# A change to a kernel

A Trainium2 kernel in raw Bass for eight cores. Each change is traced through the code before it is run; then its result is given, and at the end why.

## The inputs

From the reference program:

~~~python
kernel_name = 'mk_decoder_preln_d2_seqx_r8_a4bdd4'
~~~

The reference program's inputs, by name, type and shape, before any split over the cores:

~~~text
x: float32 [128, 64, 128]
ctx_1024: float32 [128, 64, 128]
mask_BxSxS2_ff0: float32 [128, 64, 64]
L0_attn_Wq: float32 [128, 128]
L0_attn_bq: float32 [128]
L0_attn_Wk: float32 [128, 128]
L0_attn_bk: float32 [128]
L0_attn_Wv: float32 [128, 128]
L0_attn_bv: float32 [128]
L0_attn_Wo: float32 [128, 128]
L0_attn_bo: float32 [128]
L0_attn_phase: float32 [16, 3]
L0_attn_threshold: float32 []
L0_attn_temperature: float32 []
L0_ffn_gate_w: float32 [8, 128]
L0_ffn_gate_b: float32 [8]
L0_ffn_w1: float32 [8, 256, 128]
L0_ffn_b1: float32 [8, 256]
L0_ffn_w3: float32 [8, 256, 128]
L0_ffn_b3: float32 [8, 256]
L0_ffn_w2: float32 [8, 128, 128]
L0_ffn_b2: float32 [8, 128]
L0_ffn_sw1: float32 [256, 128]
L0_ffn_sb1: float32 [256]
L0_ffn_sw3: float32 [256, 128]
L0_ffn_sb3: float32 [256]
L0_ffn_sw2: float32 [128, 128]
L0_ffn_sb2: float32 [128]
L1_attn_basis_w: float32 [64, 128]
L1_attn_core: float32 [64, 64]
L1_attn_head_residual: float32 [16, 64, 64]
L1_attn_v_w: float32 [128, 128]
L1_attn_v_b: float32 [128]
L1_attn_o_w: float32 [128, 128]
L1_attn_o_b: float32 [128]
L1_xattn_ln_g: float32 [128]
L1_xattn_ln_b: float32 [128]
L1_xattn_cln_g: float32 [128]
L1_xattn_cln_b: float32 [128]
L1_xattn_Wq: float32 [128, 1024]
L1_xattn_Wkv: float32 [128, 128]
L1_xattn_Wout: float32 [1024, 128]
L1_xattn_W1: float32 [128, 1024]
L1_xattn_W2: float32 [512, 128]
L1_ffn_w12: float32 [8, 512, 128]
L1_ffn_w3: float32 [8, 128, 256]
L1_ffn_gate_w: float32 [8, 128]
~~~

## The kernel

This version passes the check below. Parts that the changes do not touch are left out, as marked.

~~~python
import math
from contextlib import ExitStack, contextmanager
import concourse.bass as bass
from concourse import mybir
F32 = mybir.dt.float32
F32R = mybir.dt.float32r
ALU = mybir.AluOpType
ACT = mybir.ActivationFunctionType
AX = mybir.AxisListType
CORES = 8
WHOLE_BATCH, S, D = 128, 64, 128
B = WHOLE_BATCH // CORES
TOK = B * S
P = 128
TILE = 2 * S
NT = TOK // TILE
# ... lines 17 to 33 left out
def phase(nc, name):
    taken = []
    with ExitStack() as ctx:
# ... lines 37 to 39 left out
        def sems(*parts):
            return [sem(part) for part in parts]
# ... lines 42 to 47 left out
        yield sb, ps, sem, sems, open_block
# ... lines 49 to 54 left out
    def then(instruction, before=False):
# ... lines 56 to 74 left out
def layer_norm(sb, sems, name, n, twice=False):
# ... lines 76 to 78 left out
    stats_done, moments_done, inverting, shift_done, power_set, apart_dve, apart_pool = sems(*(
        f"{name}_{x}" for x in ("stats_done", "moments_done", "inverting", "shift_done", "power_set", "apart_dve", "apart_pool")))
# ... lines 81 to 84 left out
    def measure(dve, rows, i):
# ... lines 86 to 89 left out
        apart(dve, apart_dve)
# ... lines 91 to 93 left out
    def invert(pool, i):
        at = slice(i * n, (i + 1) * n)
        start, then = chain_of(pool, inverting, STEPS, apart_pool)
        start(i)
        pool.wait_ge(moments_done, i + 1)
        apart(pool, apart_pool)
# ... lines 100 to 107 left out
    def invert_first(pool):
        at = slice(0, n)
        start, then = chain_of(pool, inverting, STEPS, apart_pool)
        start(0)
        pool.wait_ge(moments_done, 1)
        apart(pool, apart_pool)
# ... lines 114 to 131 left out
def first_layer(nc, io, kept, early):
    with phase(nc, "one") as (sb, ps, sem, sems, open_block):
        HP, W = H // 2, HD + 1
        E, EX, Y, R, RING, UP_RING = 8, 9, 10, 3, 5, 6
# ... lines 136 to 142 left out
        x, q_all, vblock, scored, e, bias = kept.x, early.q_all, early.vblock, early.scored, early.e, early.bias
# ... lines 144 to 175 left out
        xnT, xnT_high, xnT_low = kept.xnT, kept.xnT_high, kept.xnT_low
        LR = S
        basis, core, core_t = (kept.latent_w[:, n:n + w] for n, w in ((0, D), (D, LR), (D + LR, LR)))
        heads = kept.latent_w[:, D + 2 * LR:].rearrange("r (h s) -> r h s", s=LR)
# ... lines 180 to 183 left out
        bank = ps("bank", [P, 8, ST])
        S_BANK, PT_BANK, O_BANK, T_BANK, Q_BANK, K_BANK = 0, 2, 4, 5, 6, 7
        Y_BANK, R_BANK = Q_BANK, K_BANK
        H_BANK, EXPERT_BANK, FRONT_BANK, C_BANK = 0, 5, 7, O_BANK
        s_ps = bank[:, S_BANK:S_BANK + 2, :].rearrange("p b t -> p (b t)")
        pt_ps = bank[:, PT_BANK:PT_BANK + 2, :].rearrange("p b t -> p (b t)")
        o_ps = bank[:, O_BANK, 0:HP * 2 * W].rearrange("p (h w) -> p h w", w=W)
        norm_set_up, norm_measure, norm_invert, norm_apply, norm_invert_first, norm_shift_first = layer_norm(sb, sems, "ln", JT)
        cross_set_up, cross_measure, cross_invert, cross_apply, *_ = layer_norm(sb, sems, "cln", 1)
        expert_set_up, expert_measure, expert_invert, expert_apply, *_ = layer_norm(sb, sems, "eln", 1)
        next_set_up, next_measure, next_invert, next_apply, *_ = layer_norm(sb, sems, "nln", JT // 2)
        x_in = [sem(f"x_in{s}") for s in range(NT // JT)]
        tpms_in, project_in, down_in, moe_in, ctx_in = sems("tpms_in", "project_in", "down_in", "moe_in", "ctx_in")
        up_in = [sem(f"up_in{g}") for g in range(EX // R)]
        step, angles_done, sines, cleared = sems("step", "angles_done", "sines", "cleared")
        warm_set, warmed, bound_ready, factors_ready, mask_done, bias_ready, xn_dve = sems(
            "warm_set", "warmed", "bound_ready", "factors_ready", "mask_done", "bias_ready", "xn_dve")
        xn_ready, t_done, xnT_ready, q_done, q_ready, k_done, k_ready, v_done, values_dve, values_act, spread_dve, spread_act, \
            spread_pool, bias_scaled = sems(
                "xn_ready", "t_done", "xnT_ready", "q_done", "q_ready", "k_done", "k_ready", "v_done", "values_dve",
                "values_act", "spread_dve", "spread_act", "spread_pool", "bias_scaled")
        s_done, added_bias, topped, shifted_ready, e_ready, pt_done, pt_ready, o_done, inverted, out_ready = sems(
            "s_done", "added_bias", "topped", "shifted_ready", "e_ready", "pt_done", "pt_ready", "o_done", "inverted", "out_ready")
        wide_ready, brow_done, brow_ready, rows_biased, squared, r_ready, r_done, rT_ready, ao_done, aoT_ready, y_done, x1_ready, \
            crossed_ready, multiplied, x2_ready = sems(
                "wide_ready", "brow_done", "brow_ready", "rows_biased", "squared", "r_ready", "r_done", "rT_ready", "ao_done",
                "aoT_ready", "y_done", "x1_ready", "crossed_ready", "multiplied", "x2_ready")
        rows_ready, front_done, front_high, front_ready, front_low, logits_done, route, exped, cw_set, cw_ready, c_done, c_ready = sems(
            "rows_ready", "front_done", "front_high", "front_ready", "front_low", "logits_done", "route", "exped", "cw_set",
            "cw_ready", "c_done", "c_ready")
        up_high_ready, up_low_ready, h_done, first_ready, product_ready, gate_clamped, linear_clamped, gated_ready, hidden_ready, expert_done, weighed_ready, added = sems(
                "up_high_ready", "up_low_ready", "h_done", "first_ready", "product_ready", "gate_clamped", "linear_clamped",
                "gated_ready", "hidden_ready", "expert_done", "weighed_ready", "added")
        next_in, latent_in, latent_step, latent_done, w_high_ready, w_low_ready, next_ready, next_done, next_high, next_rows, next_low, \
# ... lines 218 to 224 stand in the diff
        BY_VECTOR = range(2, JT)
        scale = HD ** -0.5
        BODY, LATER, ADD_LATER = 11, 3, 4
        LOGITS = (BODY, BODY + 5)
        MIX = (BODY + 4, BODY + EX + 4)
        BY_DVE, BY_ACT, BY_POOL = (range(0, 2), range(2, 3), range(0, 2), range(2, 3)), \
            (range(3, 4), range(4, 5), range(3, 4), range(4, 5)), (range(5, 6), range(6, HP), range(5, 6), range(6, HP))
        COMBINE, LATENT, NEXT, ASK = 2, BODY + 9, BODY + EX + ADD_LATER, BODY + 2 * EX
        NEXT_BANK, LATENT_STEPS = FRONT_BANK, 8
        half = lambda s: slice(s * ST, (s + 1) * ST)
        tile = lambda i: slice(i * TILE, (i + 1) * TILE)
        by_head = lambda t: t.rearrange("p (h k) -> p h k", k=S)
        wide = lambda t: t[:, :, None].broadcast_to([P, JT, E])
        late = lambda tick, fn: ((tick, JT + 1, fn), (tick + JT + 2, NT - JT - 1, lambda k: fn(JT + 1 + k)))
        def values_of(s, c):
            copy = slice(c * S, (c + 1) * S)
            products = bank[copy, PT_BANK, :].rearrange("p (t g d) -> p t g d", g=HP, d=HD)
            return vblock[copy, s * B // 2:(s + 1) * B // 2, :, c * W:c * W + HD], products
        def output_of(m):
            s, ei = divmod(m, EX)
            return s * Y + ei + (ei >= BIASED)
        def outputs_with(m):
# ... lines 247 to 257 left out
        def _(sp):
# ... lines 259 to 261 left out
            sp.dma_start(project_w[:, :], io["project_w"][:, :]).then_inc(project_in, 16)
            sp.dma_start(x[:, JT:NT, :], rows[:, JT:NT, :]).then_inc(x_in[1], 16)
            sp.dma_start(kept.latent_w[:, :], io["latent_w"][:, :]).then_inc(latent_in, 16)
            for dst, src in ((r_memory[:, :], io["ctxT"][:, :]), (decay[:, :], io["decay"][:, :])):
                sp.dma_start(dst, src).then_inc(ctx_in, 16)
            for dst, src in ((gate[:, :], io["gate0_T"][:, :]), (not_first[:, :], io["not_first"][:, :]),
                             (gate_b[:, :], io["gate0_b"].partition_broadcast(P)), (up_b[:, :, :], io["up0_b"][:, :, :]),
                             (down_b[0:EX, :], io["down0_b"][:, :])):
                sp.dma_start(dst, src).then_inc(moe_in, 16)
            for g in range(EX // R):
                if g >= UP_RING // R:
                    sp.wait_ge(up_low_ready, (g + 1) * R - UP_RING)
                at = g * R % UP_RING
                sp.dma_start(up[:, at:at + R, :, :], io["up0"][:, g * R:(g + 1) * R, :, :]).then_inc(up_in[g], 16)
            for spread in (spread_dve, spread_act, spread_pool):
                sp.wait_ge(spread, 4)
            sp.dma_start(down, io["down0"][:, :, :]).then_inc(down_in, 16)
            attention_used(sp)
            sp.dma_start(kept.weights[:, :], io["second_w"][:, :]).then_inc(next_in, 16)
        @block.gpsimd
        def _(pool):
            norm_set_up(pool)
# ... lines 284 to 289 stand in the diff
                last = pool.memset(vblock[c * S:(c + 1) * S, :, :, c * W + HD:c * W + W], 1.0)
            last.then_inc(cleared, 1)
            pool.wait_ge(cleared, 2)
            pool.memset(cw[:, :, 0:1], 1 / ALPHA).then_inc(cw_set, 1)
            norm_invert_first(pool)
            norm_invert(pool, 1)
            def spread_keys(step):
                s = step // 2
                pool.wait_ge(k_ready, s + 1)
                apart(pool, apart_pool)
                for h in BY_POOL[step]:
                    last = pool.tensor_scalar(kblock[:, h, half(s)], k_all[:, half(s)], head_mask[:, h:h + 1], 0.0, ALU.mult, ALU.add)
                last.then_inc(spread_pool, 1)
            def shift(i):
                pool.wait_ge(topped, i + 1)
                apart(pool, apart_pool)
                pool.tensor_tensor(by_head(scored[:, i % 2, :]), by_head(scored[:, i % 2, :]),
                                   top[:, i % 2, :, None].broadcast_to([P, H, S]), ALU.subtract).then_inc(shifted_ready, 1)
            def bias_rows(s):
                pool.wait_ge(brow_ready, 1)
                apart(pool, apart_pool)
                pool.wait_ge(xn_ready, s + 1)
                apart(pool, apart_pool)
                if s == 0:
                    pool.wait_ge(xn_dve, 1)
                    apart(pool, apart_pool)
                rows = x[:, s * JT:(s + 1) * JT, :]
                pool.tensor_tensor(rows, rows, brow[:, None, :].broadcast_to([P, JT, D]), ALU.add).then_inc(rows_biased, 1)
            def part_rows(i):
                pool.wait_ge(front_high, i + 1)
                apart(pool, apart_pool)
                pool.wait_ge(front_ready, i + 1)
                apart(pool, apart_pool)
                pool.tensor_tensor(xnT_low[:, tile(i)], xnT[:, tile(i)], xnT_high[:, tile(i)].bitcast(F32), ALU.subtract)\
                    .then_inc(front_low, 1)
            def add(m):
                for n in outputs_with(m):
                    pool.wait_ge(weighed_ready, n + 1)
                    apart(pool, apart_pool)
# ... lines 329 to 331 left out
            sums = kept.sums[:, :].rearrange("p (h s) -> p h s", s=LR)
            mean, by_half = kept.mean[:, :], lambda hf: heads[:, hf * HP:(hf + 1) * HP, :]
# ... lines 334 to 352 left out
            at_ticks(pool, (7 + JT - 1, 1, lambda _: part_rows(JT - 1)), (6, NT, lambda i: expert_invert(pool, i)),
                     (1, 2, lambda k: spread_keys(2 + k)), (0, NT, shift),
                     (4, NT, lambda i: cross_invert(pool, i)), *late(7, lambda i: i == JT - 1 or part_rows(i)),
                     *each((3, 6), bias_rows), (BODY + ADD_LATER, 2 * EX - LAST, add), (NEXT, 2, lambda k: next_invert(pool, k)),
# ... lines 357 to 359 left out
        def _(pe):
# ... lines 361 to 376 left out
            def project(s):
                pe.wait_ge(xnT_ready, s + 1)
                wait(pe, k_ready, s)
                pe.matmul(bank[:, K_BANK, :], wk, xnT0[:, s, :], start=True, stop=True).then_inc(k_done, 1)
                wait(pe, q_ready, s)
                pe.matmul(bank[:, Q_BANK, :], wq, xnT0[:, s, :], start=True, stop=True).then_inc(q_done, 1)
                wait(pe, values_dve, s)
                wait(pe, values_act, s)
                for b in range(B // 2):
                    for c in range(2):
                        last = pe.matmul(bank[c * S:(c + 1) * S, PT_BANK, b * S:(b + 1) * S],
                                         xnT0[:, s, b * S:(b + 1) * S], by_pair(wv)[:, :, c, :], start=True, stop=True, tile_position=(0, c * S))
                last.then_inc(v_done, 1)
            def scores(i):
                if i % JT == 0:
                    s = i // JT
                    pe.wait_ge(q_ready, s + 1)
                    for spread in (spread_dve, spread_act, spread_pool):
                        pe.wait_ge(spread, 2 * (s + 1))
                if i == 0:
                    pe.wait_ge(sines, 2)
                wait(pe, added_bias, i)
                for b in range(2):
                    at = slice(i * TILE + b * S, i * TILE + (b + 1) * S)
                    for hf in range(2):
                        rows = slice(hf * S, (hf + 1) * S)
# ... lines 403 to 408 stand in the diff
                    pe.wait_ge(values_dve, 2)
                    pe.wait_ge(values_act, 2)
                wait(pe, pt_ready, i)
                for g in range(HP):
                    last = pe.transpose(pt_ps[:, g * P:(g + 1) * P], e[:, i % 2, g * P:(g + 1) * P], ident)
                last.then_inc(pt_done, 1)
            def weigh_values(i):
                pe.wait_ge(pt_ready, i + 1)
                if i == 0:
                    pe.wait_ge(cleared, 2)
                    pe.wait_ge(brow_ready, 1)
                wait(pe, out_ready, i)
                for g in range(HP):
                    for b in range(2):
                        last = pe.matmul(bank[b * S:(b + 1) * S, O_BANK, g * 2 * W:(g + 1) * 2 * W],
                                         pt[:, i % 2, g * P + b * S:g * P + (b + 1) * S], vblock[:, 2 * i + b, g, :],
                                         start=True, stop=True, tile_position=(0, b * S))
                last.then_inc(o_done, 1)
            def bias_row(_):
                pe.wait_ge(wide_ready, 1)
                pe.matmul(bank[:, O_BANK, 0:D], bv_wide[:, :], wo, start=True, stop=True).then_inc(brow_done, 1)
            def turn_context(s):
                pe.wait_ge(r_ready, s + 1)
# ... lines 432 to 454 left out
            def gate_logits(s):
                pe.wait_ge(front_ready, (s + 1) * JT)
                pe.wait_ge(moe_in, 5 * 16)
                pe.wait_ge(out_ready, NT)
                wait(pe, c_ready, s)
                for j in range(JT):
                    t = s * JT + j
                    last = pe.matmul(bank[:, C_BANK, j * E:(j + 1) * E], xnT[:, tile(t)], gate[:, :], start=True, stop=True)
                last.then_inc(logits_done, 1)
            def turn_mix(s):
                pe.wait_ge(cw_ready, s + 1)
                for j in range(JT):
                    last = pe.transpose(bank[0:EX, C_BANK, j * P:(j + 1) * P], cw[:, s * JT + j, :], ident)
                last.then_inc(c_done, 1)
            def hidden_products(m):
                s, ei = divmod(m, EX)
                if ei == 0:
                    pe.wait_ge(front_low, (s + 1) * JT)
                if s == 0:
                    pe.wait_ge(up_low_ready, ei + 1)
                if m == 0:
                    pe.wait_ge(added_bias, NT)
                    pe.wait_ge(pt_ready, NT)
                for b in range(4):
# ... lines 479 to 484 stand in the diff
                for n in outputs_with(m):
                    s, y = expert_of(n)
                    if n == 0:
                        pe.wait_ge(aoT_ready, NT)
                        pe.wait_ge(x1_ready, NT)
                        pe.wait_ge(down_in, 16)
                    wait(pe, weighed_ready, n - 1)
                    if y == EX:
                        pe.wait_ge(c_ready, s + 1)
                    else:
                        pe.wait_ge(hidden_ready, m + 1)
                    for j in range(JT):
                        at = slice(j * P, (j + 1) * P)
                        if y == EX:
                            last = pe.matmul(bank[:, EXPERT_BANK + n % 2, at], cwT[0:EX, at], down_b[0:EX, :], start=True, stop=True)
                        else:
                            last = pe.matmul(bank[:, EXPERT_BANK + n % 2, at], hidden[:, m % R, at], down[:, y, :], start=True, stop=True)
                    last.then_inc(expert_done, 1)
            def latent_products(hf):
                pe.wait_ge(latent_step, LATENT_STEPS)
                pe.wait_ge(front_high, NT)
                pe.wait_ge(front_ready, NT)
                wait(pe, w_low_ready, hf)
                pe.matmul(bank[:, NEXT_BANK, :], basis, heads[:, hf * HP:(hf + 1) * HP, :], start=True, stop=False)
                pe.matmul(bank[:, NEXT_BANK, :], basis, core[:, None, :].broadcast_to([LR, HP, LR]), start=False, stop=True).then_inc(latent_done, 1)
            def turn_next(_):
                pe.wait_ge(next_ready, 2)
                pe.wait_ge(w_low_ready, 2)
                for j in range(JT):
                    last = pe.transpose(bank[:, NEXT_BANK, j * P:(j + 1) * P], kept.xn[:, j, :], ident)
                last.then_inc(next_done, 1)
            def ask(n):
                if n == 0:
                    pe.wait_ge(next_low, 1)
                    pe.wait_ge(first_ready, 4 * EX)
                    pe.wait_ge(product_ready, 4 * EX)
                if n >= 4:
                    pe.wait_ge((ask_act, ask_dve)[n % 2], (n - 4) // 2 + 1)
# ... lines 523 to 539 stand in the diff
            def then(instruction):
                count[0] += 1
                instruction.then_inc(step, 1)
                dve.wait_ge(step, count[0])
            row = lambda t: x[:, t, :]
            def reduce_angles():
                MAGIC = 1.5 * 2.0 ** 23
                TURN_HIGH = 6.28125
                TURN_LOW = 2 * math.pi - TURN_HIGH
                dve.wait_ge(tpms_in, 16)
                then(dve.tensor_tensor(angles[:, :, :], phases, quarters[:, :, None].broadcast_to([P, 2, HH]), ALU.add))
                then(dve.tensor_scalar(turns[:, :, :], angles[:, :, :], 1 / (2 * math.pi), MAGIC, ALU.mult, ALU.add))
                then(dve.tensor_scalar(turns[:, :, :], turns[:, :, :], MAGIC, None, ALU.subtract))
                then(dve.scalar_tensor_tensor(out=angles[:, :, :], in0=turns[:, :, :], scalar=-TURN_HIGH, in1=angles[:, :, :],
                                              op0=ALU.mult, op1=ALU.add))
                then(dve.scalar_tensor_tensor(out=angles[:, :, :], in0=turns[:, :, :], scalar=-TURN_LOW, in1=angles[:, :, :],
                                              op0=ALU.mult, op1=ALU.add))
                dve.tensor_scalar(angles[:, :, :], angles[:, :, :], math.pi, -math.pi, ALU.min, ALU.max).then_inc(angles_done, 1)
            def mask_factors():
                dve.wait_ge(sines, 1)
                then(dve.tensor_tensor(pair[:, :], angles[:, 0, :], angles[:, 1, :], ALU.mult))
                dve.tensor_tensor(factors, of_key[:, None, :].broadcast_to([P, HH, S]), pair[:, :, None].broadcast_to([P, HH, S]),
# ... lines 562 to 572 left out
            def values(s):
                dve.wait_ge(cleared, 2)
                dve.wait_ge(v_done, s + 1)
                into, products = values_of(s, 0)
                dve.tensor_copy(into, products).then_inc(values_dve, 1)
# ... lines 578 to 583 left out
            def add_bias(i):
# ... lines 585 to 588 left out
                dve.tensor_tensor(scored[:, i % 2, :], s_ps, bias[:, :], ALU.add).then_inc(added_bias, 1)
                dve.wait_ge(added_bias, i + 1)
                dve.tensor_reduce(top[:, i % 2, :], by_head(scored[:, i % 2, :]), axis=AX.X, op=ALU.max).then_inc(topped, 1)
            def normalise(i):
# ... lines 593 to 595 left out
                dve.tensor_tensor(ao[:, i, :].rearrange("p (h d) -> p h d", d=HD), o_ps[:, :, 0:HD],
                                  inv[:, i % 2, :, None].broadcast_to([P, H, HD]), ALU.mult).then_inc(out_ready, 1)
# ... lines 598 to 621 left out
            start_chain, then_route = chain_of(dve, route, ROUTE, apart_dve)
            def route_scores(s):
                start_chain(s)
                dve.wait_ge(moe_in, 5 * 16)
                logits = bank[:, C_BANK, 0:JT * E].rearrange("p (j e) -> p j e", e=E)
# ... lines 627 to 629 left out
            def route_pick(s):
# ... lines 631 to 635 left out
                then_route(dve.tensor_tensor(biased[:, :, :], score[:, :, :], gate_b[:, None, :].broadcast_to([P, JT, E]), ALU.add),
# ... lines 637 to 640 left out
            def route_mix(s):
                start_chain(s, PICKED)
                second = best[:, :, 1:2].broadcast_to([P, JT, E])
# ... lines 644 to 655 left out
            def products(m):
                ei = m % EX
                for hf in range(2):
# ... lines 659 to 661 left out
                    dve.scalar_tensor_tensor(
                        out=prod[:, m % R, hf, :], in0=bank[:, H_BANK + 2 * hf + 1, :], scalar=up_b[:, ei, 2 * hf + 1:2 * hf + 2],
# ... lines 664 to 677 left out
            def latent_low(hf):
                dve.wait_ge(w_high_ready, hf + 1)
                dve.scalar_tensor_tensor(out=latent_part(kept.w_low, hf), in0=by_latent(bank[:, NEXT_BANK, :]), scalar=LR ** -0.5,
                                         in1=latent_part(kept.w_high, hf).bitcast(F32), op0=ALU.mult, op1=ALU.subtract).then_inc(w_low_ready, 1)
# ... lines 682 to 693 left out
            def queries_next(n):
                dve.wait_ge(ask_done, n + 1)
                dve.tensor_copy(kept.qT[:, n * ST:(n + 1) * ST], bank[:, H_BANK + n % 4, :]).then_inc(ask_dve, 1)
# ... lines 697 to 713 left out
            dve.tensor_copy(bv_wide[:, :], bv.broadcast_to([P, P])).then_inc(wide_ready, 1)
            values(0)
            at_ticks(dve, (4, NT, normalise), *each(LOGITS[:1], route_scores), (BODY, 2 * EX, products), (6, NT, cross), (0, NT, add_bias),
                     (0, 1, lambda _: keys(1)), (1, 1, lambda _: values(1)),
                     (BODY - 3, 3, lambda k: [part_up(UP_RING * k // 3 + n) for n in range(UP_RING // 3)]), (4, NT, residual),
# ... lines 719 to 721 left out
                     (BODY + 3, EX - UP_RING, lambda k: part_up(UP_RING + k)), *each((LATENT, LATENT + 2), latent_low, 1),
                     (NEXT, 2, measure_next), (NEXT + 3, 1, part_next), (ASK, 1, lambda _: multiply(2 * EX - 1)), (ASK, 2, lambda k: [queries_next(HP // 2 * k + n) for n in (1, 3)]),
                     (ASK + 1, LAST, lambda k: add_last(2 * Y - LAST + k)))
        @block.scalar
        def _(act):
# ... lines 727 to 745 left out
            def values(s):
                act.wait_ge(cleared, 2)
                act.wait_ge(v_done, s + 1)
                into, products = values_of(s, 1)
                act.activation(into, products, ACT.Copy).then_inc(values_act, 1)
# ... lines 751 to 767 left out
            def evacuate_weights(i):
                act.wait_ge(pt_done, i + 1)
                wait(act, o_done, i - 1)
                act.activation(pt[:, i % 2, :], pt_ps, ACT.Copy).then_inc(pt_ready, 1)
# ... lines 772 to 793 left out
            def evacuate_mix(s):
                act.wait_ge(c_done, s + 1)
                wait(act, expert_done, (s - 1) * Y + BIASED + 1)
                act.activation(cwT[0:EX, :], bank[0:EX, C_BANK, :], ACT.Copy, scale=ALPHA).then_inc(c_ready, 1)
            def body(m):
                ei = m % EX
                act.wait_ge(moe_in, 5 * 16)
                for hf in range(2):
                    act.wait_ge(h_done, 4 * m + 2 * hf + 1)
                    wait(act, product_ready, 2 * (m - R) + hf + 1)
                    act.activation(first[:, m % R, hf, :], bank[:, H_BANK + 2 * hf, :], ACT.Identity,
# ... lines 805 to 826 left out
            def latent_high(hf):
                act.wait_ge(latent_done, hf + 1)
                act.activation(latent_part(kept.w_high, hf), by_latent(bank[:, NEXT_BANK, :]), ACT.Copy, scale=LR ** -0.5).then_inc(w_high_ready, 1)
            def normalise_next(k):
                next_apply(act, lambda t: kept.xn[:, t, :], row, k, next_ready)
# ... lines 832 to 836 left out
            def queries_next(n):
                act.wait_ge(ask_done, n + 1)
                act.activation(kept.qT[:, n * ST:(n + 1) * ST], bank[:, H_BANK + n % 4, :], ACT.Copy).then_inc(ask_act, 1)
# ... lines 840 to 854 left out
            at_ticks(act, *each(LOGITS[:1], route_exponentials), (BODY, 2 * EX, body), (ASK, 1, lambda _: gate(2 * EX - 1)),
# ... lines 856 to 858 left out
                     (3, UP_RING, part_up), (BODY + 1, EX - UP_RING, lambda k: part_up(UP_RING + k)), (5, NT, normalise_cross),
                     *late(6, normalise_front), *each(LOGITS[1:], lambda _: route_exponentials(1), 1), *each(MIX, evacuate_mix),
                     (BODY + LATER, 2 * EX, weigh), *each((LATENT, LATENT + 2), latent_high), (NEXT + 1, 2, normalise_next),
                     (NEXT + 3, 1, evacuate_next), (ASK, 2, lambda k: [queries_next(HP // 2 * k + n) for n in (0, 2)]))
def second_layer(nc, io, kept):
    with phase(nc, "two") as (sb, ps, sem, sems, open_block):
        HP, W, KV, C, E = H // 2, HD + 1, 64, 4, 8
        RING, UP_RING, UP_GROUP = 3, 4, 2
        x, xn, xnT, xnT_high, xnT_low = kept.x, kept.xn, kept.xnT, kept.xnT_high, kept.xnT_low
        ident, basis_t, wv, wo, wkv, bo, bv, gain, offset, cgain, coffset = (
            kept.weights[:, sum(SECOND_W[:n]):sum(SECOND_W[:n + 1])] for n in range(len(SECOND_W)))
        bv_wide, brow, warm = sb("bv_wide", [P, P]), sb("brow", [P, D]), sb("warm", [P, 1])
        w_high, w_low = kept.w_high, kept.w_low
        query_memory = kept.qT
# ... lines 873 to 876 left out
        with ExitStack() as latent_only:
            early = lambda part, shape: latent_only.enter_context(nc.sbuf_tensor(f"two_{part}", shape, F32))
# ... lines 879 to 887 left out
        mask, wout = kept.mask, sb("wout", [P, 2, HP, D])
# ... lines 889 to 900 left out
        bank = ps("bank", [P, 8, ST])
        two_banks = lambda at: bank[:, at:at + 2, :].rearrange("p b t -> p (b t)")
        S_BANK, PT_BANK, O_BANK, T_BANK, CONTEXT_BANK, YX_BANK, FRONT_BANK = 0, 2, 4, 5, 6, 6, 7
        FEED_BANKS, DOWN_BANK, H_BANK, EXPERT_BANK, LOGIT_BANK = (2, 4, 2, 4, 0, 0, 0, 0), (4, 0), 0, 4, (5, 6)
        s_ps, pt_ps = two_banks(S_BANK), two_banks(PT_BANK)
        o_ps = bank[:, O_BANK, 0:HP * 2 * W].rearrange("p (h w) -> p h w", w=W)
        norm_set_up, norm_measure, norm_invert, norm_apply, *_ = layer_norm(sb, sems, "ln", JT)
        cnorm_set_up, cnorm_measure, cnorm_invert, cnorm_apply, *_ = layer_norm(sb, sems, "cln", JT)
        again_set_up, again_measure, again_invert, again_apply, *_ = layer_norm(sb, sems, "xln", 1, twice=True)
        expert_set_up, expert_measure, expert_invert, expert_apply, *_ = layer_norm(sb, sems, "eln", 1)
        stored = io["stored_out"]
        causal_in, ctx_in, feed_in, wout_in, mask_in, wq_in, moe_in, down_in = sems(
            "causal_in", "ctx_in", "feed_in", "wout_in", "mask_in", "wq_in", "moe_in", "down_in")
        up_in = [sem(f"up_in{g}") for g in range(E // UP_GROUP)]
        w_parted_high, w_parted_low, cleared, warm_set, wide_ready, brow_done, brow_ready, rows_biased, \
            xn_ready, t_done, row_high, row_ready, row_low, k_done, k_ready, v_done, v_act, v_dve, q_done, q_act, q_dve = sems(
# ... lines 917 to 919 left out
        s_done, added_bias, topped, shifted_ready, e_ready, pt_done, pt_ready, o_done, inverted, out_ready, ao_done, aoT_ready, \
            y_done, x4_ready = sems(
                "s_done", "added_bias", "topped", "shifted_ready", "e_ready", "pt_done", "pt_ready", "o_done", "inverted",
                "out_ready", "ao_done", "aoT_ready", "y_done", "x4_ready")
        cn_ready, c_done, c_ready, kx_done, kx_ready, vx_done, vx_ready = sems(
            "cn_ready", "c_done", "c_ready", "kx_done", "kx_ready", "vx_done", "vx_ready")
        again_ready, front_done, front_high, front_ready, front_low, w1_high_ready, w1_low_ready, feed_done, tangents_ready, \
            gates_ready, feed_ready, down_done, x5_ready = sems(
                "again_ready", "front_done", "front_high", "front_ready", "front_low", "w1_high_ready", "w1_low_ready",
                "feed_done", "tangents_ready", "gates_ready", "feed_ready", "down_done", "x5_ready")
        sx_done, masked, topx, shiftx_ready, ex_ready, summed, invertx, share_ready, ptx_done, ptx_ready, ox_done, \
            oT_ready, yx_done, x6_ready = sems(
                "sx_done", "masked", "topx", "shiftx_ready", "ex_ready", "summed", "invertx", "share_ready", "ptx_done",
                "ptx_ready", "ox_done", "oT_ready", "yx_done", "x6_ready")
        rows_ready, last_done, last_high, last_ready, last_low, logits_done, route, exped, cw_ready, up_high_ready, \
            up_low_ready, h_done, first_ready, hidden_ready, expert_done, added = sems(
                "rows_ready", "last_done", "last_high", "last_ready", "last_low", "logits_done", "route", "exped", "cw_ready",
                "up_high_ready", "up_low_ready", "h_done", "first_ready", "hidden_ready", "expert_done", "added")
        apart_pool, apart_dve = sems("apart_pool", "apart_dve")
# ... lines 939 to 941 left out
        WIDE, BODY, LATER = 11, 22, 2
        ASK = (((2, range(0, 4)), (3, range(4, HP))), ((8, range(HP, HP + 2)), (9, range(HP + 2, HP + 4)), (10, range(HP + 4, 2 * HP))),
# ... lines 944 to 946 left out
        LOGITS = (BODY + 1, BODY + 5)
# ... lines 948 to 952 left out
        wide = lambda t: t[:, :, None].broadcast_to([P, H, S])
        both_copies = [(c, slice(c * S, (c + 1) * S)) for c in range(2)]
        rows_of_half = lambda s: x[:, s * JT:(s + 1) * JT, :]
        def values_of(s, c):
            copy = slice(c * S, (c + 1) * S)
            products = bank[copy, PT_BANK, :].rearrange("p (t g d) -> p t g d", g=HP, d=HD)
# ... lines 959 to 973 left out
        def asks(fn, chosen=slice(None), later=0):
            return [[(tick + later, 1, lambda _, steps=steps: [fn(n) for n in steps[chosen]]) for tick, steps in ticks] for ticks in ASK]
# ... lines 976 to 987 left out
        def early_used(eng):
            for used in (s_done, added_bias, o_done):
# ... lines 990 to 1015 left out
        def _(pool):
            def clear(into, value=0.0):
                count[0] += 1
                pool.memset(into, value).then_inc(cleared, 1)
                pool.wait_ge(cleared, count[0])
            count = [0]
# ... lines 1022 to 1029 left out
            def shift(i):
                pool.wait_ge(topped, i + 1)
                apart(pool, apart_pool)
                pool.tensor_tensor(by_head(scored[:, i % 2, :]), by_head(scored[:, i % 2, :]), wide(top[:, i % 2, :]),
                                   ALU.subtract).then_inc(shifted_ready, 1)
            def bias_rows(s):
                pool.wait_ge(brow_ready, 1)
                apart(pool, apart_pool)
                if s == 1:
                    pool.wait_ge(xn_ready, 1)
                    apart(pool, apart_pool)
                pool.tensor_tensor(rows_of_half(s), rows_of_half(s), brow[:, None, :].broadcast_to([P, JT, D]), ALU.add)\
                    .then_inc(rows_biased, 1)
            def part_front(i, high, ready, low):
                pool.wait_ge(high, i + 1)
                apart(pool, apart_pool)
                pool.wait_ge(ready, i + 1)
                apart(pool, apart_pool)
                pool.tensor_tensor(xnT_low[:, tile(i)], xnT[:, tile(i)], xnT_high[:, tile(i)].bitcast(F32), ALU.subtract).then_inc(low, 1)
            part_last = lambda i: part_front(i, last_high, last_ready, last_low)
            def shift_wide(i):
                pool.wait_ge(topx, i + 1)
                apart(pool, apart_pool)
                pool.tensor_tensor(by_head(scored[:, i % 2, :]), by_head(scored[:, i % 2, :]), wide(top[:, i % 2, :]),
                                   ALU.subtract).then_inc(shiftx_ready, 1)
            def share(i):
                pool.wait_ge(invertx, i + 1)
                apart(pool, apart_pool)
# ... lines 1058 to 1065 left out
        def _(pe):
# ... lines 1067 to 1077 left out
            def project_values(s):
# ... lines 1079 to 1081 left out
                for b in range(B // 2):
                    at = slice(s * ST + b * S, s * ST + (b + 1) * S)
                    for c, copy in both_copies:
                        last = pe.matmul(bank[copy, PT_BANK, b * S:(b + 1) * S], xnT[:, at], by_pair(wv)[:, :, c, :],
                                         start=True, stop=True, tile_position=(0, c * S))
                last.then_inc(v_done, 1)
            def ask(n):
                if n < HP:
                    pe.wait_ge(row_low, 1)
                else:
                    pe.wait_ge(front_low, (JT // 2, JT)[n % HP // 4] if n < 2 * HP else NT)
                if n == HP:
                    pe.wait_ge(w_parted_low, 1)
                    pe.wait_ge(added_bias, NT)
                if n == HP + 4:
                    pe.wait_ge(pt_ready, NT)
                if n == 2 * HP:
                    pe.wait_ge(vx_ready, 2)
                    pe.wait_ge(front_high, NT)
                    pe.wait_ge(front_ready, NT)
                before = [k for k in range(n // HP * HP, n) if ASK_BANKS[k] == ASK_BANKS[n]]
                if before:
                    pe.wait_ge((q_act, q_dve)[before[-1] % 2], before[-1] // 2 + 1)
                for g, at, columns in query_of(n)[3]:
                    last = product_of_parts(pe, bank[:, ASK_BANKS[n], columns], (w_high[:, g, :], w_low[:, g, :]),
                                            (xnT_high[:, at], xnT_low[:, at]))
                last.then_inc(q_done, 1)
            def scores(i):
# ... lines 1110 to 1112 left out
                wait(pe, added_bias, i)
                quarters(pe, i, keys_all).then_inc(s_done, 1)
            def turn_weights(i):
# ... lines 1116 to 1119 left out
                wait(pe, pt_ready, i)
# ... lines 1121 to 1123 left out
            def weigh_values(i):
                pe.wait_ge(pt_ready, i + 1)
# ... lines 1126 to 1155 left out
            def context_keys(s):
                pe.wait_ge(c_ready, s + 1)
# ... lines 1158 to 1214 left out
            def weigh_wide(i):
# ... lines 1216 to 1221 left out
                for b, tokens in both_copies:
                    for c, rows in both_copies:
                        into = (c + b) % 2 * S
                        last = pe.matmul(bank[into:into + S, O_BANK + b, :], context_v[rows, 2 * i + b, :], ptx[rows, i % 2, :, tokens],
                                         start=True, stop=True, tile_position=(c * S, into))
# ... lines 1227 to 1252 left out
            def hidden_products(m):
# ... lines 1254 to 1261 left out
                for b in range(4):
# ... lines 1263 to 1265 left out
                    product_of_parts(pe, bank[:, H_BANK + b, :], (up_high[:, ei, b, :], up_low[:, ei, b, :]),
# ... lines 1267 to 1283 left out
            at_ticks(pe, (0, NT, scores), (WIDE, NT, scores_wide), (1, 1, lambda _: project_keys(1)),
                     (1, 1, lambda _: project_values(1)), (0, 1, turn_rows), *asks(ask)[0], (2, 1, bias_row),
                     (WIDE + 3, NT, turn_wide), (WIDE + 4, NT, weigh_wide), (BODY, 2 * E, hidden_products),
# ... lines 1287 to 1289 left out
                     *each(CONTEXT, context_values, 2), *asks(ask)[1], *feeds(feed_forward, (0, 1, 2, 4, 6)),
                     (WIDE + 5, NT, project_wide), *each(DOWN, feed_down), *asks(ask)[2], *feeds(feed_forward, (3, 5, 7)),
                     *each(LOGITS, gate_logits), (BODY + LATER, 2 * E, outputs))
        @block.vector
        def _(dve):
# ... lines 1295 to 1303 left out
            def values(s):
                dve.wait_ge(v_done, s + 1)
                into, products = values_of(s, 0)
                dve.tensor_copy(into, products).then_inc(v_dve, 1)
            def queries(n):
# ... lines 1309 to 1311 left out
                into, products, scale, _ = query_of(n)
                dve.tensor_scalar(into, products, scale, None, ALU.mult).then_inc(q_dve, 1)
            def add_bias(i):
# ... lines 1315 to 1318 left out
                dve.tensor_tensor(scored[:, i % 2, :], s_ps, causal[:, :], ALU.add).then_inc(added_bias, 1)
                dve.wait_ge(added_bias, i + 1)
                dve.tensor_reduce(top[:, i % 2, :], by_head(scored[:, i % 2, :]), axis=AX.X, op=ALU.max).then_inc(topped, 1)
            def normalise(i):
# ... lines 1323 to 1325 left out
                dve.tensor_tensor(ao[:, i, :].rearrange("p (h d) -> p h d", d=HD), o_ps[:, :, 0:HD],
                                  inv[:, i % 2, :, None].broadcast_to([P, H, HD]), ALU.mult).then_inc(out_ready, 1)
# ... lines 1328 to 1362 left out
            def mask_scores(i):
# ... lines 1364 to 1368 left out
                dve.tensor_tensor(by_head(scored[:, i % 2, :]), by_head(s_ps), mask[:, i, None, :].broadcast_to([P, H, S]), ALU.add)\
# ... lines 1370 to 1393 left out
            start_chain, then_route = chain_of(dve, route, ROUTE, apart_dve)
            def route_scores(s):
# ... lines 1396 to 1404 left out
                then_route(dve.scalar_tensor_tensor(out=shifted[:, :, :], in0=biased[:, :, :], scalar=2.0,
                                                    in1=both[:, :, :].broadcast_to([P, JT, E]), op0=ALU.mult, op1=ALU.subtract))
            def route_pick(s):
                start_chain(s, EXP_INPUT)
                second = best[:, :, 1:2].broadcast_to([P, JT, E])
# ... lines 1410 to 1414 left out
                then_route(dve.tensor_tensor(rank[:, :, :], rank[:, :, :], above_n[:, :, None].broadcast_to([P, JT, E]), ALU.add))
# ... lines 1416 to 1422 left out
            def products(m):
                for hf in range(2):
# ... lines 1425 to 1427 left out
                    dve.tensor_tensor(hidden[:, m % RING, hf, :], bank[:, H_BANK + 2 * hf + 1, :], first[:, m % RING, hf, :], ALU.mult)\
# ... lines 1429 to 1443 left out
            dve.tensor_copy(bv_wide[:, :], bv.broadcast_to([P, P])).then_inc(wide_ready, 1)
            at_ticks(dve, (4, NT - 1, normalise), *asks(queries, BY_DVE, 1)[1][:2], (WIDE + 6, NT, residual_wide), (WIDE + 2, NT, sums),
# ... lines 1446 to 1448 left out
                     *asks(queries, BY_DVE)[2], *feeds(feed_forward), (BODY, 2 * E, products),
                     (DOWN[0], 1, lambda _: add_feed(0)), (9, 1, part_w1), *each(LOGITS, route_scores),
                     *each(LOGITS, route_pick, 2), (BODY + LATER + 1, 2 * E, add), (BODY - 3, E, part_up))
        @block.scalar
        def _(act):
# ... lines 1454 to 1474 left out
            def values(s):
                act.wait_ge(v_done, s + 1)
                into, products = values_of(s, 1)
                act.activation(into, products, ACT.Copy).then_inc(v_act, 1)
            def queries(n):
# ... lines 1480 to 1482 left out
                into, products, scale, _ = query_of(n)
                act.activation(into, products, ACT.Copy, scale=scale).then_inc(q_act, 1)
# ... lines 1485 to 1488 left out
            def evacuate_weights(i):
                act.wait_ge(pt_done, i + 1)
                wait(act, o_done, i - 1)
                act.activation(pt[:, i % 2, :], pt_ps, ACT.Copy).then_inc(pt_ready, 1)
# ... lines 1493 to 1495 left out
            def evacuate_context(s):
                act.wait_ge(c_done, s + 1)
                act.activation(cnT[:, half(s)], bank[:, CONTEXT_BANK, :], ACT.Identity, bias=coffset, scale=cgain).then_inc(c_ready, 1)
# ... lines 1499 to 1554 left out
            def body(m):
                for hf in range(2):
# ... lines 1557 to 1560 left out
                    act.activation(first[:, m % RING, hf, :], bank[:, H_BANK + 2 * hf, :], ACT.Silu).then_inc(first_ready, 1)
            act.wait_ge(warm_set, 1)
            act.activation(warm[:, :], warm[:, :], ACT.Exp)
            keys(0)
            normalise()
            at_ticks(act, (BODY, 2 * E, body), (BODY, 1, lambda _: normalise_last(JT)), *each(CONTEXT, evacuate_context, 1),
                     *each(CONTEXT, context_keys, 2), *each(CONTEXT, context_values, 3), (1, 1, lambda _: keys(1)),
                     (0, 2, values), (0, 1, evacuate_rows), (WIDE + 1, NT, exponentials_wide), *asks(queries, BY_ACT)[0],
                     (4, NT, evacuate_outputs), (2, NT, evacuate_weights), (1, NT, exponentials), (WIDE + 3, NT, evacuate_wide),
                     (6, NT, front), (WIDE + 7, NT, last_front), *asks(queries, BY_ACT)[2], *feeds(tangents),
                     (4, 1, part_weights), (6, 1, part_w1), (WIDE + 4, NT, outputs_wide), (5, NT, normalise_again),
                     (WIDE + 6, JT, normalise_last), (WIDE + 7 + JT, JT - 1, lambda k: normalise_last(JT + 1 + k)),
                     *each(LOGITS, route_exponentials, 1), (BODY - 3, E, part_up), *asks(queries, BY_ACT)[1])
SECOND_W = (P, S, D, D, 2 * S, D, 1, 1, 1, 1, 1)
class Buffers:
    pass
def build(nc, io):
    io["stored_out"] = [nc.alloc_semaphore(name=f"out_stored{u}") for u in range(2)]
    with ExitStack() as whole:
        def keep(part, shape, dtype=F32):
            return whole.enter_context(nc.sbuf_tensor(f"kept_{part}", shape, dtype))
        kept, early = Buffers(), Buffers()
        kept.x, kept.xnT = keep("x", [P, NT, D]), keep("xnT", [P, TOK])
        kept.xnT_high, kept.xnT_low = (keep(n, [P, TOK], F32R) for n in ("xnT_high", "xnT_low"))
        kept.latent_w, kept.mean, kept.sums = (keep(n, [S, w]) for n, w in (("latent_w", D + 2 * S + H * S), ("mean", S), ("sums", H * S // 2)))
        with ExitStack() as attention:
            def take(part, shape):
                return attention.enter_context(nc.sbuf_tensor(f"early_{part}", shape, F32))
            early.q_all, early.vblock = take("q_all", [P, TOK]), take("vblock", [P, B, H // 2, 2 * (HD + 1)])
            early.scored, early.e, early.bias = take("scored", [P, 2, HK]), take("e", [P, 2, HK]), take("bias", [P, HK])
            early.pt_memory, early.angle_memory = take("pt_memory", [P, 2 * HK]), take("angle_memory", [P, 2 * TOK])
# ... lines 1592 to 1597 stand in the diff
def constants():
    import numpy as np
    f = np.float32
    token = np.arange(TILE) % S
    turn = np.arange(S) / S * (2.0 * math.pi)
    sin, cos, sin_half, cos_half = np.sin(turn), np.cos(turn), np.sin(turn / 2), np.cos(turn / 2)
    waves = [(sin, cos, "c0", "c1"), (-sin, sin, "c0", "s1"), (cos, cos, "s0", "c1"), (-cos, sin, "s0", "s1")]
    for of_key, name in ((sin, "c1"), (cos, "s1")):
        waves += [(cos_half, of_key * cos_half, name, "c2"), (-sin_half, of_key * sin_half, name, "c2"),
                  (-sin_half, of_key * cos_half, name, "s2"), (-cos_half, of_key * sin_half, name, "s2")]
    for of_query, name in ((cos, "c0"), (-sin, "s0")):
        waves += [(sin_half * of_query, cos_half, name, "c2"), (cos_half * of_query, sin_half, name, "c2"),
                  (cos_half * of_query, cos_half, name, "s2"), (-sin_half * of_query, sin_half, name, "s2")]
    term = np.zeros((S, 2 * S), f)
    term[:len(waves)] = [np.concatenate([of_query, of_key]) for of_query, of_key, *_ in waves]
    which = np.full((S, 2), -1)
    which[:len(waves)] = [[int(n[1]) for n in names] for *_, names in ((w[0], w[1], w[2:]) for w in waves)]
    quarter = np.zeros((S, 2), f)
    quarter[:len(waves)] = [[math.pi / 2 if n[0] == "c" else 0.0 for n in w[2:]] for w in waves]
    head = np.arange(P)[:, None] // HD % (H // 2) == np.arange(H // 2)[None, :]
    seen = token[:, None] >= np.arange(S)[None, :]
    decay = np.where(np.arange(ST) % S == 0, 0.0, 0.9).astype(f)
    first_expert = np.where(np.arange(JT * 8) % 8 == 0, 0.0, 1.0).astype(f)
    return {
# ... lines 1622 to 1626 left out
        "decay": np.broadcast_to(decay, (P, ST)),
        "not_first": np.broadcast_to(first_expert, (P, JT * 8)),
# ... lines 1629 to 1632 left out
def layouts(x):
# ... lines 1634 to 1640 left out
    return {
        **{n: c[n] for n in ("causal", "decay", "not_first")},
        "project_w": np.concatenate([c["ident"], g("L0_attn_Wq"), g("L0_attn_Wk"), g("L0_attn_Wv"), g("L0_attn_Wo"),
                                     col(g("L0_attn_bq")), col(g("L0_attn_bk")), col(g("L0_attn_bv")), c["head_mask"],
                                     np.broadcast_to(g("L0_attn_bo"), (P, D)),
                                     *(np.broadcast_to(g(n).reshape(1, 1), (P, 1)) for n in ("L0_attn_threshold", "L0_attn_temperature"))], 1),
# ... lines 1647 to 1653 left out
        "second_w": np.concatenate([c["ident"], g("L1_attn_basis_w").T, g("L1_attn_v_w").T, g("L1_attn_o_w").T, g("L1_xattn_Wkv"),
                                    np.broadcast_to(g("L1_attn_o_b"), (P, D)),
# ... lines 1656 to 1688 left out
~~~

## The check

Each version is built for the chip and then run in the instruction-level simulator with its race detector on. The run must end, and the outputs must be finite and agree with the reference within bounds. A version can fail by a data race, a semaphore race, a deadlock, NaN or inf, wrong values, a read of memory that it has not written, or a refusal by the build. The simulator fills memory that was never written with NaN and refuses most reads of bytes that still belong to an earlier tile.

## Change 1, to the kernel above

~~~diff
--- before.py
+++ after.py
@@ -218,7 +218,7 @@
             ask_done, ask_act, ask_dve = sems(
                 "next_in", "latent_in", "latent_step", "latent_done", "w_high_ready", "w_low_ready", "next_ready", "next_done", "next_high",
                 "next_rows", "next_low", "ask_done", "ask_act", "ask_dve")
-        apart_pool, apart_dve = sems("apart_pool", "apart_dve")
+        apart_pool, apart_dve, idle_set = sems("apart_pool", "apart_dve", "idle_set")
         block = open_block()
         BIASED, LAST = 7, 2
         ROUTE, EXP_INPUT, PICKED = 12, 2, 7
@@ -284,6 +284,7 @@
             cross_set_up(pool)
             expert_set_up(pool)
             next_set_up(pool)
+            pool.memset(kept.idle[:, :].bitcast(F32), 1.0).then_inc(idle_set, 1)
             pool.memset(vblock[:, :, :, :], 0.0).then_inc(cleared, 1)
             pool.wait_ge(cleared, 1)
             for c in range(2):
@@ -403,6 +404,15 @@
                         last = pe.matmul(s_ps[b * S:(b + 1) * S, hf * ST:(hf + 1) * ST], q_all[rows, at],
                                          kblock[rows, :, at], start=True, stop=True, tile_position=(hf * S, b * S))
                 last.then_inc(s_done, 1)
+            def stay_busy(into, count):
+                for _ in range(count):
+                    pe.matmul(bank[:, into, :], kept.idle[:, :], kept.idle[:, None, :].broadcast_to([P, 4, P]), start=True, stop=True)
+            def busy_before_turn(i):
+                pe.wait_ge(pt_ready, i)
+                stay_busy(PT_BANK, 3 if i < 5 else 4)
+            def busy_after_scores(_):
+                pe.wait_ge(added_bias, NT)
+                stay_busy(S_BANK, 4)
             def turn_weights(i):
                 pe.wait_ge(e_ready, i + 1)
                 if i == 0:
@@ -479,6 +489,8 @@
                     if b % 2 == 0:
                         wait(pe, first_ready, 2 * m + b // 2 - 1)
                         wait(pe, product_ready, 2 * m + b // 2 - 1)
+                    if m < 4 and b == 2:
+                        stay_busy(H_BANK + b, 3)
                     product_of_parts(pe, bank[:, H_BANK + b, :], (up_high[:, ei, b, :], up_low[:, ei, b, :]),
                                      (xnT_high[:, half(s)], xnT_low[:, half(s)])).then_inc(h_done, 1)
             def outputs(m):
@@ -523,17 +535,21 @@
                 product_of_parts(pe, bank[:, H_BANK + n % 4, :], (kept.w_high[:, n, :], kept.w_low[:, n, :]),
                                  (xnT_high[:, half(0)], xnT_low[:, half(0)])).then_inc(ask_done, 1)
             mask_sums()
+            pe.wait_ge(idle_set, 1)
             pe.wait_ge(project_in, 16)
             turn_rows(0)
             project(0)
             turn_rows(1)
             at_ticks(pe, (0, NT, scores), (0, 1, lambda _: project(1)), (0, 1, bias_row), *each(LOGITS[:1], gate_logits),
                      (BODY, 2 * EX, hidden_products),
+                     (3, NT - 1, lambda k: busy_before_turn(k + 1)),
                      (4, JT, turn_outputs), (2, NT, turn_weights), (4 + JT, JT, lambda k: turn_outputs(JT + k)),
                      (4, NT, project_outputs), (3, NT, weigh_values), *late(7, turn_front), (2, 2, turn_context),
                      *each(LOGITS[1:], lambda _: gate_logits(1)), *each(MIX, turn_mix), *each((LATENT, LATENT + 2), latent_products),
                      (NEXT + 3, 1, turn_next), (BODY + LATER, 2 * EX, outputs),
-                     (ASK, 2, lambda k: [ask(HP // 2 * k + n) for n in range(HP // 2)]))
+                     (ASK, 2, lambda k: [ask(HP // 2 * k + n) for n in range(HP // 2)]), (NT, BODY - NT, busy_after_scores))
+            pe.wait_ge(c_ready, 2)
+            stay_busy(C_BANK, 8)
         @block.vector
         def _(dve):
             count = [0]
@@ -1592,6 +1608,7 @@
         kept.qT, kept.xn = keep("qT", [P, 2 * H // 2 * ST]), keep("xn", [P, NT, D])
         kept.w_high, kept.w_low = (keep(n, [P, H // 2, P], F32R) for n in ("w_high", "w_low"))
         kept.weights = keep("weights", [P, sum(SECOND_W)])
+        kept.idle = keep("idle", [P, P], F32R)
         kept.mask, _ = keep("mask", [P, NT, S]), keep("rest_of_attention", [P, S])
         first_layer(nc, io, kept, early)
         second_layer(nc, io, kept)
~~~

### Trace

**Step 1. The hunks.**
- Semaphore line: `idle_set` joins `apart_pool, apart_dve`.
- Pool: memsets `kept.idle` to 1.0 through a bitcast to F32, `idle_set` +1.
- PE helpers: `stay_busy(into, count)` issues one-bank matmuls; `busy_before_turn(i)` uses PT_BANK = 2; `busy_after_scores` uses S_BANK = 0.
- `hidden_products`: for m < 4 and b == 2, three idle matmuls into bank 2.
- PE schedule: a wait on `idle_set`, seven `busy_before_turn` calls, three `busy_after_scores` calls, then a wait on `c_ready` 2 and eight matmuls into C_BANK = 4.
- `build`: `kept.idle`, [128, 128] F32R, is allocated after `kept.weights` and before `kept.mask`.

**Step 2. Operands of the idle matmul.** The stationary operand is 128 columns. The moving operand `kept.idle[:, None, :].broadcast_to([P, 4, P])` has 4 × 128 = 512 columns, and the output `bank[:, into, :]` is 512 fp32, 2 KiB. The Trainium skill's PSUM page allows one bank per matmul, so the shape is legal. The memset writes F32 bits into a tensor that the PE reads as F32R; 1.0 is exact in any rounding. Whether the builder objects to an F32 producer for an F32R operand is not shown by the printed lines.

**Step 3. Does PT_BANK collide?** NT = 8 and JT = 4. First trip: k = 0, i = 1, tick 3. It waits `pt_ready` ≥ 1, which `evacuate_weights(0)` posts after reading both PT banks. `turn_weights(0)` at tick 2 had already waited for `values_dve` 2 and `values_act` 2, so the value products are read too. Middle trip: i = 4, tick 6, `pt_ready` ≥ 4. Last trip: i = 7, tick 9, `pt_ready` ≥ 7. Each is followed on the same PE queue by `turn_weights(i)`, which overwrites; the tensor page states that matmuls complete in program order, so `pt_done` covers the idle writes. The bank is closed by `pe.wait_ge(pt_ready, i)`.

**Step 4. Does the earlier wait close a cycle?** At tick 6 the PE waits for `evacuate_weights(3)`. That needs `pt_done` 4, from PE tick 5, and `o_done` 2, from `weigh_values(1)` at tick 4. Both precede it. The ACT schedule entry for this function is among the left-out lines, but the printed dependencies give no cycle.

**Step 5. S_BANK after the scores.** The calls are at ticks 8, 9 and 10. Each waits `added_bias` ≥ 8, which the eighth `dve.tensor_tensor(scored…, s_ps, …)` posts after its read. `add_bias(7)` is at DVE tick 7 and its scores are at PE tick 7. The printed neighbours ahead of it there, `normalise(3)` and `cross`, depend on PE work of earlier ticks: `weigh_values(3)` is at tick 6. Bank 0 is next written by `hidden_products(0)` on the same queue. No conflict or cycle appears.

**Step 6. Bank 2 inside the expert loop.** m = 0, b = 2: the waits `added_bias` 8 and `pt_ready` 8 have passed, and the bank is free. m = 1, b = 2: `wait(pe, first_ready, 2)`; `first_ready` rises twice per m, and its second increment for m = 0 is the ACT read of `H_BANK + 2`. m = 3: the wait is 6, again the previous read of bank 2. The real product starts afterwards in that bank, and groups 0 and 1 are in other banks, so no open sum loses its bits.

**Step 7. The tail in C_BANK.** `evacuate_mix` runs twice and is the printed source of `c_ready`, so 2 means that the second read of bank 4 is over. The attention's readers finished earlier: `gate_logits` waits `out_ready` NT. In the second layer the first uses of bank 4 are PE writes, behind these on the queue.

**Step 8. Which bytes does `kept.idle` own?** `s_ps` spans two banks and is added to `bias`, so HK = 1024; H = 16. The `attention` stack is closed before `kept.qT` is allocated, so the later tensors reuse its space. In fp32 words per partition, the early tensors stand at:
- `q_all` 0–1024
- `vblock` 16 × 8 × 18 = 2304 words, to 3328
- `scored` to 5376
- `e` to 7424
- `bias` to 8448
- `pt_memory` to 10496
- `angle_memory` to 12544

The kept ones over the same start are `qT` 16 × 512 = 8192, `xn` to 9216, `w_high` and `w_low` to 11264, and `weights` of 128 + 64 + 128 + 128 + 128 + 128 + 5 = 709 words to 11973. Then `idle` is 11973–12101, `mask` to 12613, and `rest_of_attention` to 12677. Before the change the last end was 12549, just over 12544, which agrees with the name `rest_of_attention`. Allocator padding is not shown, but a few words do not alter the picture.

**Step 9. Is that overlap ordered?** `idle` covers words 1477–1605 of `early.angle_memory`. The other reusers are held back: `attention_used(sp)` precedes the load of `kept.weights`. The new memset is not: it stands right after `next_set_up(pool)`, before every Pool wait for attention data, and its increment is waited on only by the PE. The PE then reads `kept.idle` from tick 3 to the end of the phase. Any writer of those words of `angle_memory` in another engine during attention meets the PE reads with no order that the printed lines show.

**Step 10. Does somebody use those words?** The carving of `angle_memory` stands in left-out lines. It is taken as 2 × TOK = 2048 words for the attention; `factors` is HH × S words and is written by DVE at the start, and `angles` and `turns` are scratch of the same stage. A buffer of exactly two TOK halves suggests both are used, and words 1477–1605 are in the middle of the second. DVE's early writes wait on `tpms_in` and `sines`, neither of which follows the memset. This part is inferred, not read.

**Step 11. Space and new names.** Phase tensors shift up by 512 bytes; the total cannot be formed. `idle_set` is created once, incremented once and waited for at 1.

**Step 12. Weighing.** The PSUM side closes everywhere; its riskiest access is the idle write to bank 2 at m = 1, closed by the `first_ready` wait. The fault expected first is in SBUF: `kept.idle` lies over attention scratch while it is written at once and read throughout. The race detector would be likely to report that before damaged factors or keys show as wrong values. A pass remains possible if those 128 words are unused, and a refusal over the F32R producer is a smaller risk.

Verdict before the run: it fails with a data race (chance of passing: 24 in 100).

### Result

The version read memory that it had not written, or went out of bounds.

~~~text
RuntimeError: Attempt to read data for sbuf tensor kept_idle (id: 25) accessed memory that's potentially conflicting with
  - early_angle_memory (line 1604, 
~~~

## Trying a fix

Step 9 found it, with the words counted in step 8. The message's `kept_idle` is the sbuf tensor `kept.idle` that `stay_busy` reads, and `early_angle_memory` is the attention buffer beneath it. Its line 1604 is that buffer's `take` line; the rest is cut.

~~~diff
--- before.py
+++ after.py
@@ -1600,4 +1600,5 @@
         kept.xnT_high, kept.xnT_low = (keep(n, [P, TOK], F32R) for n in ("xnT_high", "xnT_low"))
         kept.latent_w, kept.mean, kept.sums = (keep(n, [S, w]) for n, w in (("latent_w", D + 2 * S + H * S), ("mean", S), ("sums", H * S // 2)))
+        kept.idle = keep("idle", [P, P], F32R)
         with ExitStack() as attention:
             def take(part, shape):
@@ -1609,5 +1610,4 @@
         kept.w_high, kept.w_low = (keep(n, [P, H // 2, P], F32R) for n in ("w_high", "w_low"))
         kept.weights = keep("weights", [P, sum(SECOND_W)])
-        kept.idle = keep("idle", [P, P], F32R)
         kept.mask, _ = keep("mask", [P, NT, S]), keep("rest_of_attention", [P, S])
         first_layer(nc, io, kept, early)
~~~

Allocated before the `attention` stack opens, `kept.idle` shares no byte with an early tensor. Against the version before change 1, early and reusing tensors both move up by 128 words, so their mutual overlaps stay as they were there, and the kept end is near word 12677, covering the early end of 12672. The space total is that of the version which already built. The remaining risk is a hidden PSUM race or a semaphore order among the new waits, which the trace did not find. Chance of passing: 88 in 100.

The patched version passed the check.

The run confirms that the moved line clears the refusal and that no other fault followed; the patched version was not run on a chip. It cures the overlap, adds no order and gives up no part of the change. The first try's "that buffer's `take` line" is inexact: counted from the hunk headers, 1604 is the `return attention.enter_context(...)` inside `take`, and `angle_memory` is requested on 1607.

## Why change 1 failed

The check's own text gives the rule: most reads of bytes that still belong to an earlier tile are refused. `pe.wait_ge(idle_set, 1)` orders the PE behind the memset; it does not keep attention accesses from reclaiming the bytes later. Before the change, words 11973 to 12101 belonged to `kept.mask`, whose load stands in left-out lines; `kept.weights` ends at 11973, and its load stands behind `attention_used(sp)`. Which attention access reclaimed the bytes is not printed. On a chip the matter is unclear, though the idle products appear to be discarded.

The trace in hindsight. The cause was reached; the way of failing was not. The word counts of steps 8 and 9 hold on a recount.

Step 12 went wrong: "The race detector would be likely to report that before damaged factors or keys show as wrong values." It weighed a race against wrong values and left out the third possibility, which the check's own text lists. The `stay_busy` matmuls read `kept.idle[:, :]` while the attention is running. Applying the check's sentence to a PE read that follows an attention write of these bytes would have moved the forecast to a refused read of another tensor's memory.

Step 9 named the PE reads beside the Pool write, but treated both only as missing order. Its "The other reusers are held back" goes further than its evidence, which is the one load of `kept.weights`. The PSUM steps 3 to 7 hold on recounting, and the refusal over the F32R producer that steps 2 and 12 kept open did not come: the patched version has the same memset.

To carry over. When a buffer is added after a closed allocation scope, add up its offset against the scope's tensors and check that its first write and read are ordered after the last use of the bytes that it shares with them. In this simulator, reading such bytes too early can be reported as a read of another tensor's memory.
